# A change to a kernel

A Trainium2 kernel in Tile. Each change is traced through the code before it is run; then its result is given, and at the end why.

## The inputs

From the reference program:

~~~python
kernel_name = 'mk_gnn_preln_d2_gnn_r32_a7c874'
~~~

The reference program's inputs, by name, type and shape:

~~~text
x: float32 [3125, 128]
src: int32 [103125]
dst: int32 [103125]
edge_type_16: int32 [103125]
L0_gnn_W0: float32 [128, 256]
L0_gnn_b0: float32 [256]
L0_gnn_W1: float32 [256, 256]
L0_gnn_b1: float32 [256]
L0_gnn_W2: float32 [256, 256]
L0_gnn_b2: float32 [256]
L0_gnn_W3: float32 [256, 128]
L0_gnn_b3: float32 [128]
L0_gnn_a0: float32 [1]
L0_gnn_a1: float32 [1]
L0_gnn_a2: float32 [1]
L0_gnn_g0: float32 [256]
L0_gnn_beta0: float32 [256]
L0_gnn_g1: float32 [256]
L0_gnn_beta1: float32 [256]
L0_gnn_g2: float32 [256]
L0_gnn_beta2: float32 [256]
L1_gnn_W: float32 [3, 16, 128, 128]
L1_gnn_root: float32 [3, 128, 128]
L1_gnn_bias: float32 [3, 128]
~~~

## The kernel

This version passes the check below. Parts that the changes do not touch are left out, as marked.

~~~python
from contextlib import ExitStack
import math
import concourse.bass as bass
import concourse.tile as tile
from concourse import mybir
from concourse.bass import ds
from concourse.masks import make_identity
from concourse._compat import with_exitstack
F32 = mybir.dt.float32
F16 = mybir.dt.float16
BF = mybir.dt.bfloat16
I32 = mybir.dt.int32
# ... lines 13 to 18 left out
P = 128
# ... lines 20 to 22 left out
NR = 16
D = 128
H = 256
E = 103125
EC = 806
# ... lines 28 to 36 left out
GA, TA, CA = 8, 3, 13
RA = 32 * TA
IA = NB * GA
GR, TR, CR = 64, 18, 7
RR = 7 * TR
# ... lines 42 to 44 left out
GS, TS, CT = 16, 5, 6
def windows(size, tiles):
    found = []
    for k in range(tiles):
        lo = max(n for n in range(size) if 33 * n + 5 * math.sqrt(32 * n) <= P * k)
        hi = min([n for n in range(size) if 33 * (n + 1) - 5 * math.sqrt(32 * (n + 1)) >= P * (k + 1)] + [size - 1])
        found.append((lo, hi))
    return found
def bounds(win, size, tiles):
    lows, highs = {}, {}
    for k, (lo, hi) in enumerate(win):
        highs[lo] = min(highs.get(lo, tiles * P), P * k)
# ... lines 57 to 62 left out
def general(ctx: ExitStack, tc: tile.TileContext, a: dict, out: bass.AP):
# ... lines 64 to 67 left out
    ps_a = ctx.enter_context(tc.tile_pool(name="ps_a", bufs=4, space=PSUM))
# ... lines 69 to 94 left out
    with tc.tile_pool(name="prep", bufs=1) as prep, tc.tile_pool(name="pw", bufs=2) as pw:
# ... lines 96 to 98 left out
        last = E - (P - 1) * EC
        for t, name, fill in ((dst_i, "dst", NP - 1), (src_i, "src", 0), (typ_i, "edge_type_16", 0)):
# ... lines 101 to 103 left out
            nc.sync.dma_start(t[P - 1:, :last], v[(P - 1) * EC:].rearrange("(p j) -> p j", p=1))
# ... lines 105 to 117 left out
        nc.vector.scalar_tensor_tensor(c_f, hi_f, float(NR), typ_i, op0=ALU.mult, op1=ALU.add)
# ... lines 119 to 122 left out
        def bucket(b):
            oh = pw.tile([P, EC], BF, name="oh")
# ... lines 125 to 134 left out
        before = prep.tile([P, P], F32, name="before")
        nc.vector.tensor_scalar(before, iota_f, pidx, None, op0=ALU.is_gt)
# ... lines 137 to 160 left out
        ones_e = prep.tile([P, EC], BF, name="ones_e")
# ... lines 162 to 178 left out
        for j in range(EC):
# ... lines 180 to 185 left out
            scatters.append(s)
# ... lines 187 to 223 left out
    for i in range(3):
        t = row(f"L0_gnn_a{i}", 1)
        nc.scalar.activation(t, t, AF.Sigmoid)
        sig.append(t)
# ... lines 228 to 230 left out
    for i, wd in ((1, H), (2, H), (3, D)):
        t = keep.tile([P, 2, wd], F32, name=f"W{i}")
        nc.scalar.dma_start(t, a[f"L0_gnn_W{i}"].rearrange("(k p) o -> p k o", p=P))
        Wn.append(t)
# ... lines 235 to 375 left out
def index_edges(tc, a, c_d, s_d, h_d, dinv, viol):
    nc = tc.nc
    with ExitStack() as x:
# ... lines 379 to 386 left out
        last = E - (P - 1) * EC
        for t, name, fill, q in ((dst_i, "dst", NP, nc.sync), (src_i, "src", 0, nc.scalar),
                                 (typ_i, "edge_type_16", 0, nc.sync)):
            v = a[name]
            nc.vector.memset(t[96:, last:], fill)
            for p0, p1 in ((0, 112), (112, P - 1)):
                q.dma_start(t[p0:p1, :], v[p0 * EC:p1 * EC].rearrange("(p j) -> p j", j=EC))
            q.dma_start(t[P - 1:, :last], v[(P - 1) * EC:].rearrange("(p j) -> p j", p=1))
# ... lines 395 to 450 left out
        for b in range(NB):
            junk = wk.tile([P, SEG], BF, name="junk")
            nc.vector.tensor_scalar(junk[:, :NSEG], hb, ncol[:, b:b + 1], None, op0=ALU.is_lt, op1=ALU.add,
                                    accum_out=n_seg[:, b:b + 1])
        at = prep.tile([P, NB], F32, name="at")
        nc.vector.tensor_scalar(at, n_seg, -1.0, 0.0, op0=ALU.add, op1=ALU.max)
        nc.vector.tensor_scalar(at, at, float(SEG), None, op0=ALU.mult)
        at_i = prep.tile([P, NB], I32, name="at_i")
        nc.vector.tensor_copy(at_i, at)
        s = prep.tile([P, NB + 1], F32, name="s")
        nc.vector.memset(s, float(E))
        for b in range(NB):
# ... lines 463 to 465 left out
            junk = wk.tile([P, SEG], BF, name="junk")
# ... lines 467 to 470 left out
        nc.vector.tensor_add(s[:, :NB], s[:, :NB], at)
# ... lines 472 to 482 left out
        ok = prep.tile([P, EC], BF, name="ok")
# ... lines 484 to 495 left out
def fits(nc, prep, s_d, viol):
# ... lines 497 to 500 left out
    ok = prep.tile([NGR, wide], BF, name="fit")
# ... lines 502 to 533 left out
def gnn_kernel(ctx: ExitStack, tc: tile.TileContext, a: dict, out: bass.AP):
# ... lines 535 to 546 left out
def regular(ctx: ExitStack, tc: tile.TileContext, a: dict, out: bass.AP, c_d, s_d, h_d, dinv, viol):
# ... lines 548 to 553 left out
    ident_b = keep.tile([P, P], BF, name="ident_b")
    nc.vector.tensor_copy(ident_b, ident)
    ones_b = keep.tile([P, P], BF, name="ones_b")
# ... lines 557 to 582 left out
    with ExitStack() as gx:
# ... lines 584 to 586 left out
        keep3 = ctx.enter_context(tc.tile_pool(name="keep3", bufs=1, side="right"))
        tails = gx.enter_context(ExitStack())
        agt = tails.enter_context(tc.tile_pool(name="agt", bufs=2, side="right"))
        first = gx.enter_context(ExitStack())
        ps_b = gx.enter_context(tc.tile_pool(name="ps_b", bufs=2, space=PSUM))
        ps_a = gx.enter_context(tc.tile_pool(name="ps_a", bufs=4, space=PSUM))
        ps_m = gx.enter_context(tc.tile_pool(name="ps_m", bufs=2, space=PSUM))
        adj_d = [dram.tile([P, NB * 4 * P], BF, name=f"adj_d{q}") for q in range(NQ)]
# ... lines 595 to 597 left out
        x3n = gk.tile([P, NB, 3, H], BF, name="x3a")
        fk = first.enter_context(tc.tile_pool(name="fk", bufs=1))
        x3 = fk.tile([P, NB, 3, D], BF, name="x3")
        v2 = fk.tile([P, CA * RA, 2], F16, name="v2")
        u2 = fk.tile([P, CA * RA, 2], F16, name="u2")
        def gathered_words(pool, rows_, tiles, groups, cols, size):
# ... lines 604 to 624 left out
            at = pool.tile([n, cols], I32, name="at")
            first = s_d[: cols * groups * size].rearrange("(c g e) o -> g c (e o)", c=cols, g=groups)[:, :, 0]
            for k in range(tiles):
                nc.sync.dma_start(at[k * groups:(k + 1) * groups, :], first)
            nc.vector.tensor_scalar(at, at, k_f, None, op0=ALU.add)
            w = pool.tile([n, cols, P], I32, name="w")
            for c in range(cols):
                nc.gpsimd.indirect_dma_start(out=w[:, c, :], out_offset=None, in_=c_d,
                                             in_offset=bass.IndirectOffsetOnAxis(ap=at[:, c:c + 1], axis=0))
# ... lines 634 to 654 left out
        with tc.tile_pool(name="tw", bufs=1) as tw:
            hx = x3n.rearrange("p b s h -> p (b s h)")[:, :2 * NB * D].bitcast(F32).rearrange("p (b d) -> p b d", d=D)
            nc.scalar.dma_start(hx, h_d.rearrange("(b p) d -> p b d", p=P))
            w, at = gathered_words(tw, RA, TA, 32, CA, GA)
            lo_a = tw.tile([RA, 1], F32, name="lo_a")
            for k, (lo, hi) in enumerate(WINA):
# ... lines 661 to 664 left out
            for i in range(3):
# ... lines 666 to 670 left out
                dsig.append(d)
            Wn = []
            for i, (K, wd) in enumerate(((1, H), (2, H), (2, H), (2, D))):
                t = gk.tile([P, K, wd], F32, name=f"W{i}")
                nc.scalar.dma_start(t, a[f"L0_gnn_W{i}"].rearrange("(k p) o -> p k o", p=P))
                Wn.append(t)
# ... lines 677 to 684 left out
            for c in range(0, CA, 5):
# ... lines 686 to 689 left out
                nc.vector.tensor_tensor(rc, dc, at[:, k, None].to_broadcast([RA, n, P]), op=ALU.subtract)
# ... lines 691 to 702 left out
        def hot(pool, numbers, table, width, t0, n, name, room=None, wide=None):
# ... lines 704 to 709 left out
        def aggregate(x3_, adj, q, halves, F, steps=iter(()), pool=agt):
# ... lines 711 to 719 left out
            t = pool.tile([P, halves if pool is not agt else 2, 512], F32, name="at_s")
# ... lines 721 to 726 left out
        def tail_steps(i, q, t, x3n):
            cs = agt.tile([P, 4, H], F32, name="cs")
            for j, b in enumerate(nodes(q)):
# ... lines 730 to 740 left out
            for j, b in enumerate(nodes(q)):
# ... lines 742 to 769 left out
        oneh = first.enter_context(tc.tile_pool(name="oneh", bufs=2))
# ... lines 771 to 783 left out
        before = other_rows()
        for q in range(NQ):
            adj = ap_.tile([P, NB, 4 * P], BF, name="adj")
            for jj, j in enumerate(nodes(q)):
                for g8 in range(0, 16, 8):
                    t0 = (j // 2) * RA + 16 * (j % 2) + g8
                    hot_v = [hot(oneh, iota_k, v2, ((hi + 1 - lo) * NB + 1) // 2 * 2, t0 + 32 * k, 8, f"ov{k}")
                             for k, (lo, hi) in enumerate(WINA)]
                    hot_u = [hot(oneh, iota_k, u2, P, t0 + 32 * k, 8, f"ou{k}") for k in range(TA)]
                    next(before, None)
                    for g in range(0, 8, 2):
                        pb = ps_b.tile([P, 512], F32, name="p_b")
                        for gg in range(2):
                            for k, (lo, hi) in enumerate(WINA):
                                nc.tensor.matmul(pb[:, gg * IA + lo * NB:gg * IA + (hi + 1) * NB], hot_u[k][:, g + gg, :],
                                                 hot_v[k][:, g + gg, :(hi + 1 - lo) * NB], start=(gg == 0 and k == 0),
                                                 stop=(gg == 1 and k == TA - 1), skip_group_check=True)
                        n0 = jj * P + (g8 + g) * GA
                        nc.scalar.copy(adj[:, :, n0:n0 + 2 * GA].rearrange("p i (h n) -> p i h n", h=2),
                                       pb[:, :2 * IA].rearrange("p (h n i) -> p i h n", h=2, n=GA))
# ... lines 804 to 812 left out
        first.close()
        late = gx.enter_context(ExitStack())
        lp = late.enter_context(tc.tile_pool(name="late", bufs=1))
        x3_ = lp.tile([P, NB, 3, H], BF, name="x3b")
        slots_d = dram.tile([4, NB * CT, P], F16, name="slots_d")
        key_s = keep3.tile([P, 4, NB, CT, 2], F16, name="key_s")
        key_x = keep3.tile([P, NB, 2], F16, name="key_x")
        src_x = keep3.tile([P, 4], I32, name="src_x")
        codes_d = dram.tile([NB, P], F16, name="codes_d")
        flag2 = keep3.tile([1, 1], I32, name="flag2")
        def slot_tiles():
            NT = TS * NB
# ... lines 825 to 827 left out
            with tc.tile_pool(name="sc", bufs=1) as sc, tc.tile_pool(name="sw", bufs=1) as sw:
# ... lines 829 to 845 left out
                at = sc.tile([NT, 4], I32, name="at")
                rows_s = s_d[: NB * P].rearrange("(b p) o -> b (p o)", p=P)
                for k in range(TS):
                    nc.sync.dma_start(at[k * NB:(k + 1) * NB, :], rows_s[:, 0:4 * GS:GS])
                nc.vector.tensor_scalar(at, at, k_f, None, op0=ALU.add)
                s5 = sc.tile([NB, 5], I32, name="s5")
                nc.sync.dma_start(s5, rows_s[:, 0:5 * GS:GS])
# ... lines 853 to 864 left out
                for q in range(4):
                    fe = sw.tile([P, 6, NT], F32, name="fe")
                    with tc.tile_pool(name="sr", bufs=1) as sr:
                        w = sr.tile([NT, P], I32, name="w")
                        nc.gpsimd.indirect_dma_start(out=w, out_offset=None, in_=c_d,
                                                     in_offset=bass.IndirectOffsetOnAxis(ap=at[:, q:q + 1], axis=0))
# ... lines 871 to 880 left out
                        nc.vector.tensor_scalar(rel, rel, b_f, float(q * GS), op0=ALU.subtract, op1=ALU.subtract)
                        nc.vector.tensor_scalar(v, rel, float(GS), None, op0=ALU.is_lt)
# ... lines 883 to 911 left out
                    with tc.tile_pool(name="si", bufs=1) as si, tc.tile_pool(name="sp", bufs=2) as sp:
# ... lines 913 to 917 left out
                        cell = hot(si, iota_k, c2, NB - 1, 0, NT, "cell")
# ... lines 919 to 952 left out
                    nc.tensor.matmul(pt[:, :NT], below, exh, start=True, stop=False, skip_group_check=True)
                    nc.tensor.matmul(pt[:, :NT], ones_h, pst, start=False, stop=True, skip_group_check=True)
                    nc.tensor.matmul(pt[:, NT:NT + NB], ones_h, exn, start=False, stop=True, skip_group_check=True)
# ... lines 956 to 965 left out
                    nc.vector.scalar_tensor_tensor(tm, til, -float(CT), ex, op0=ALU.add, op1=ALU.mult)
                    nc.vector.tensor_sub(til, til, tm)
                    yield
                    with tc.tile_pool(name="su", bufs=1) as su, tc.tile_pool(name="sv", bufs=3) as sv:
# ... lines 970 to 981 left out
                        for k in range(TS):
                            for t0, n in ((k * NB, 13), (k * NB + 13, 12)):
                                u = hot(sv, iota_k, at2, P, t0, n, "u", 13)
                                for t in range(t0, t0 + n):
                                    b = t % NB
                                    nc.tensor.matmul(po[:, b * 15:(b + 1) * 15], u[:, t - t0, :], F[:, t, :],
                                                     start=(t == 0), stop=(t == NT - 1), skip_group_check=True)
                        sl = su.tile([P, NB, CT], F32, name="sl")
                        pv = po[:, :NB * 15].rearrange("p (b f) -> p b f", f=15)
                        nc.vector.tensor_scalar(sl, pv[:, :, 0:12:2], -1.0, None, op0=ALU.add)
                        nc.vector.tensor_scalar(key_s[:, q, :, :, :],
                                                pv[:, :, 1:12:2][:, :, :, None].to_broadcast([P, NB, CT, 2]), -1.0, None,
                                                op0=ALU.add)
                        nc.vector.tensor_add(xf, xf, pv[:, :, 12:15])
                        if q:
                            nc.vector.tensor_scalar(xk, pv[:, :, 13], 0.0, float(q * GS * NR), op0=ALU.is_gt, op1=ALU.mult)
# ... lines 998 to 1002 left out
                        for h, (r0, n) in enumerate(((0, 72), (72, 78))):
# ... lines 1004 to 1009 left out
                so = ends.enter_context(tc.tile_pool(name="so", bufs=1))
# ... lines 1011 to 1023 left out
                at = so.tile([P, NB], F32, name="at_o")
                nc.vector.tensor_tensor(at, pt[:, :NB], over, op=ALU.mult)
                nc.vector.tensor_scalar(xk, at, float(SP), None, op0=ALU.is_ge, op1=ALU.add, accum_out=viol[:, 13:14])
# ... lines 1027 to 1030 left out
                nc.vector.tensor_add(at, at, pl)
# ... lines 1032 to 1034 left out
                nc.vector.scalar_tensor_tensor(xk, at, 257.0, code, op0=ALU.add, op1=ALU.subtract)
# ... lines 1036 to 1038 left out
                nc.vector.scalar_tensor_tensor(at, at, 1.0, over, op0=ALU.add, op1=ALU.mult)
                at2 = so.tile([P, NB, 2], F16, name="at_o2")
                nc.vector.tensor_scalar(at2, at[:, :, None].to_broadcast([P, NB, 2]), -1.0, None, op0=ALU.add)
                fo = so.tile([P, NB, 2], F16, name="fo")
                nc.vector.tensor_copy(fo, xf[:, :, 0:3:2])
                uo = hot(so, iota_k, at2, P, 0, NB, "uo")
                yield
                pt = ps_b.tile([P, 512], F32, name="p_b")
                for b in range(NB):
                    o = b // SB * 2
                    nc.tensor.matmul(pt[:, o:o + 2], uo[:, b, :], fo[:, b, :], start=(b == 0), stop=(b == NB - 1),
                                     skip_group_check=True)
# ... lines 1051 to 1054 left out
                nc.vector.tensor_scalar(src_x, xs, -1.0, 0.0, op0=ALU.add, op1=ALU.max)
# ... lines 1056 to 1071 left out
        def stream(q):
            adj = ap_.tile([P, NB, 4 * P], BF, name="adj")
# ... lines 1074 to 1088 left out
        def relation_tiles():
            with tc.tile_pool(name="tr", bufs=1) as tr:
                rel2 = tr.tile([P, CR * RR, 2], F16, name="rel2")
                typ2 = tr.tile([P, CR * RR, 2], F16, name="typ2")
                with tc.tile_pool(name="trw", bufs=1) as tw:
                    w, at = gathered_words(tw, RR, TR, 7, CR, GR)
                    yield
                    rel, d_i = relative(tw, w, at)
# ... lines 1097 to 1117 left out
                with tc.tile_pool(name="trc", bufs=1) as tw, tc.tile_pool(name="trh", bufs=2) as th:
# ... lines 1119 to 1123 left out
                    for c in range(CR):
                        for k in range(TR):
                            for g in range(7 * c, 7 * c + 7):
                                seen.setdefault((g // 32, g % 4), []).append((c, k, g))
                    ends = {v[i]: i for v in seen.values() for i in (0, -1)}
                    for c in range(CR):
                        for k0 in range(0, TR, 6):
                            t0 = c * RR + k0 * 7
                            wd = (max(WIN[k][1] - WIN[k][0] for k in range(k0, k0 + 6)) + 2) // 2 * 2
                            hr = hot(th, iota_k, rel2, wd, t0, 42, "hr", wide=18)
                            ht = hot(th, iota_k, typ2, NR, t0, 42, "ht")
                            for t in range(42):
# ... lines 1136 to 1138 left out
                                nc.tensor.matmul(pc[g // 32][o:o + NR, n0 + lo:n0 + hi + 1], ht[:, t, :],
                                                 hr[:, t, :hi + 1 - lo], start=ends.get((c, k, g)) == 0,
                                                 stop=ends.get((c, k, g)) == -1, skip_group_check=True)
# ... lines 1142 to 1148 left out
                        yield
                    wt = tw.tile([GR, 13 * 4, NR], F32, name="wt")
                    for c0 in range(0, 13, 4):
                        n = min(4, 13 - c0)
                        pt = ps_b.tile([P, 512], F32, name="p_b")
                        for c in range(n):
                            nc.tensor.transpose(pt[:GR, c * P:(c + 1) * P], wi[:, c0 + c, :], ident)
                        nc.scalar.copy(wt[:, 4 * c0:4 * (c0 + n), :],
                                       pt[:GR, :n * P].rearrange("p (g r) -> p g r", r=32)[:, :, :NR])
                    nc.sync.dma_start(winv_d[:NGR * GR, :].rearrange("(g n) r -> n g r", n=GR), wt[:, :NGR, :])
                    yield
        xT = keep2.tile([P, NB * P], F32, name="xT")
        X = keep2.tile([P, NB, 3, D], BF, name="X")
        tabs = [dram.tile([NP, 3 * D], BF, name=f"tab{i}") for i in range(2)]
        def store(b, X, table):
            nc.sync.dma_start(table[b * P:(b + 1) * P, :], X[:, b, :, :].rearrange("p s d -> p (s d)"))
        def first_rows(blocks):
            for b in blocks:
                h = wk.tile([P, D], F32, name="hr")
                normed(h, x_sb[:, b, :], b)
                nc.vector.tensor_scalar_max(h, h, 0.0)
                pt = ps_m.tile([P, 512], F32, name="p_m")
                nc.tensor.transpose(pt[:, :P], h, ident)
                nc.scalar.copy(xT[:, b * P:(b + 1) * P], pt[:, :P])
                split(X[:, b, :, :], h, D)
                store(b, X, tabs[0])
        def slots(pool, b):
            sr = pool.tile([P, 4, CT * P], F16, name="sr")
            nc.sync.dma_start(sr, slots_d[:, b * CT:(b + 1) * CT, :].rearrange("q j s -> q (j s)")[None, :, :]
                              .to_broadcast([P, 4, CT * P]))
            cv = pool.tile([P, P], F16, name="cv")
            nc.sync.dma_start(cv, codes_d[b:b + 1, :].to_broadcast([P, P]))
            return sr, cv
        begin = slots(keep2, NB - 1)
        x3 = x3n
        a3 = gx.enter_context(tc.tile_pool(name="a3", bufs=2, side="right"))
        steps = relation_tiles()
        next(steps)
        def residual(q, t):
            pt = ps_m.tile([P, 512], F32, name="p_m")
            b0, n = nodes(q)[0], len(nodes(q))
            for j in range(n):
                nc.tensor.transpose(pt[:, j * P:(j + 1) * P], t[:, 0, j * P:(j + 1) * P], ident)
            nc.vector.tensor_tensor(x_sb[:, b0:b0 + n, :], x_sb[:, b0:b0 + n, :],
                                    rows["b3"][:, None, :].to_broadcast([P, n, D]), op=ALU.add)
            for j, b in enumerate(nodes(q)):
                nc.vector.scalar_tensor_tensor(x_sb[:, b, :], pt[:, j * P:(j + 1) * P], dinv[:, b:b + 1],
                                               x_sb[:, b, :], op0=ALU.mult, op1=ALU.add)
                stats(x_sb[:, b, :], b)
            deviations(b0, b0 + n)
        def between(q, t):
            if q:
                residual(q - 1, t)
                yield
            next(steps, None)
            yield
            if q:
                first_rows(nodes(q - 1)[:2])
                yield
            next(steps, None)
            yield
            if q:
                first_rows(nodes(q - 1)[2:])
                yield
        t = None
        for q in range(NQ):
            other = between(q, t)
            t = aggregate(x3, stream(q), q, 1, D, other, a3)
            for _ in other:
                pass
        for _ in steps:
            pass
        residual(NQ - 1, t)
        first_rows(nodes(NQ - 1))
    touched = [[k for k, (lo, hi) in enumerate(WIN) if lo < 32 * h + 32 and hi >= 32 * h] for h in range(2)]
    def rgcn_mixed(X):
        with ExitStack() as rx:
            wts = rx.enter_context(tc.tile_pool(name="wts", bufs=2))
            xp = rx.enter_context(tc.tile_pool(name="xp", bufs=1))
            edge = rx.enter_context(tc.tile_pool(name="edge", bufs=20))
# ... lines 1229 to 1234 stand in the diff
            wvp = rx.enter_context(tc.tile_pool(name="wvp", bufs=3))
            srp = rx.enter_context(tc.tile_pool(name="srp", bufs=2))
            ps_g = rx.enter_context(tc.tile_pool(name="ps_g", bufs=4, space=PSUM))
            ps_a = rx.enter_context(tc.tile_pool(name="ps_a3", bufs=2, space=PSUM))
            ps_p = rx.enter_context(tc.tile_pool(name="ps_p", bufs=1, space=PSUM))
            ps_m = rx.enter_context(tc.tile_pool(name="ps_m3", bufs=1, space=PSUM))
            pid = rx.enter_context(tc.tile_pool(name="pid", bufs=1)).tile([P, 2], F16, name="pid")
# ... lines 1242 to 1248 stand in the diff
                t = wvp.tile([P, GR * NR], F32, name="wv")
                nc.sync.dma_start(t, winv_d[g * GR:(g + 1) * GR, :].rearrange("n r -> (n r)")[None, :]
                                  .to_broadcast([P, GR * NR]))
                return t
            order = [NB - 1] + list(range(NB - 1))
            coming = [(*begin, [weights(2 * order[0])])]
            def layer(l, X, Xn, todo, late_s):
                table, after = tabs[l % 2], tabs[(l + 1) % 2]
                W = wts.tile([P, NR, D], F32, name="Wr")
                nc.scalar.dma_start(W, a["L1_gnn_W"][l].rearrange("r d o -> d r o"))
                root = wts.tile([P, D], F32, name="root")
                nc.scalar.dma_start(root, a["L1_gnn_root"][l])
                bias = wts.tile([P, 1], F32, name="bias")
                nc.scalar.dma_start(bias, a["L1_gnn_bias"][l].rearrange("(p o) -> p o", o=1))
                gs = None
                def scaled(gs, p, wv, n0):
                    nc.vector.tensor_tensor(gs[:, :, n0:n0 + 32].rearrange("p r n -> p n r"),
                                            p.rearrange("p (n r) -> p n r", r=NR),
                                            wv.rearrange("p (n r) -> p n r", r=NR), op=ALU.mult)
                def gather(pool, at, name):
                    m = pool.tile([P, 3, D], BF, name=name)
                    nc.gpsimd.indirect_dma_start(
                        out=m.rearrange("p s d -> p (s d)"), out_offset=None, in_=table,
                        in_offset=bass.IndirectOffsetOnAxis(ap=at, axis=0))
                    return m
                def project(b0, b1, gs):
                    n, o = min(b1 * P, NGR * GR) - b0 * P, b0 % 2 * P
                    po = ps_m.tile([P, 512], F32, name="p_m")
                    nc.tensor.matmul(po[:, :n], root, xT[:, b0 * P:b0 * P + n], start=True, stop=False)
                    for r in range(NR):
                        nc.tensor.matmul(po[:, :n], W[:, r, :], gs[:, r, o:o + n], start=False, stop=(r == NR - 1))
                    nc.scalar.activation(xT[:, b0 * P:b0 * P + n], po[:, :n], AF.Relu if l < 2 else AF.Identity,
                                         bias=bias)
                def rows_out(b):
                    for m in (min(P, NGR * GR - b * P),):
                        pt = ps_m.tile([P, 512], F32, name="p_m")
                        nc.tensor.transpose(pt[:m, :P], xT[:, b * P:b * P + m], ident)
                        h = wk.tile([P, D], F32, name="hr")
                        if l < 2:
                            if m < P:
                                nc.vector.memset(h, 0.0)
                                nc.vector.tensor_copy(h[:m, :], pt[:m, :P])
                                split(Xn[:, b, :, :], h, D)
                            else:
                                nc.scalar.copy(Xn[:, b, 0, :], pt[:, :P])
                                nc.vector.tensor_sub(h, pt[:, :P], Xn[:, b, 0, :])
                                nc.scalar.copy(Xn[:, b, 1, :], h)
                                nc.vector.tensor_sub(Xn[:, b, 2, :], h, Xn[:, b, 1, :])
                            store(b, Xn, after)
                        else:
                            n1 = min(P, N - b * P)
                            nc.vector.tensor_add(h[:n1, :], pt[:n1, :P], x_sb[:n1, b, :])
                            nc.sync.dma_start(out[b * P:b * P + n1, :], h[:n1, :])
                for at, b in enumerate(order):
                    sr, cv, wv = coming.pop()
                    g, two = 2 * b + 1, 2 * b + 1 < NGR
                    if b % 2 == 0:
                        gs = agg.tile([P, NR, 2 * P], F32, name="gs")
                    t0 = (g // 7) * RR + g % 7
                    GV = gp.tile([P, 3, P], BF, name="GV")
                    nc.vector.tensor_tensor(GV.rearrange("p k (c w) -> p k c w", w=2),
                                            cv.rearrange("p (c w) -> p c w", w=2)[:, None, :, :]
                                            .to_broadcast([P, 3, P // 2, 2]),
                                            pid3[:, :, None, :].to_broadcast([P, 3, P // 2, 2]), op=ALU.is_equal)
                    mV = mp.tile([P, 3 * D], BF, name="mV")
                    msgs = [gather(edge, src_t[:, t0 + 7 * k:t0 + 7 * k + 1], "msg") for k in range(TR if two else 0)]
                    pa, k = None, 0
                    GQ, S, Sx, pb = {}, {}, {}, {}
                    first = at == 0
                    seq = sorted(range(4 * CT), key=lambda t: first and t % CT == CT - 1)
                    S5 = None
                    plan = plans.get(at, plans[None])
# ... lines 1321 to 1327 stand in the diff
                                sr[:, :, (CT - 1) * P:].rearrange("p q (c w) -> p q c w", w=2),
                                pid[:, None, None, :].to_broadcast([P, 4, P // 2, 2]), op=ALU.is_equal)
                            S5 = selp.tile([P, 6, 17 * NR], BF, name="sel")
                            nc.vector.tensor_tensor(
                                S5[:, :4, :GS * NR].rearrange("p j (c w) -> p j c w", w=2),
                                iota_k[:, :GS * NR].rearrange("p (c w) -> p c w", w=2)[:, None, :, :]
                                .to_broadcast([P, 4, GS * NR // 2, 2]),
                                key_s[:, :, b, CT - 1, None, :].to_broadcast([P, 4, GS * NR // 2, 2]), op=ALU.is_equal)
                        for q in range(4):
                            if CT * q not in tiles:
                                continue
                            if first and q > 1:
                                for f in late_s:
                                    f()
                                late_s.clear()
                            G = gp.tile([P, CT * P], BF, name="G")
                            nc.vector.tensor_tensor(G.rearrange("p (c w) -> p c w", w=2),
                                                    sr[:, q, :].rearrange("p (c w) -> p c w", w=2),
                                                    pid[:, None, :].to_broadcast([P, CT * P // 2, 2]), op=ALU.is_equal)
                            S[q] = hotp.tile([P, CT, GS * NR], BF, name="S")
                            nc.vector.tensor_tensor(
                                S[q].rearrange("p j (c w) -> p j c w", w=2),
                                iota_k[:, :GS * NR].rearrange("p (c w) -> p c w", w=2)[:, None, :, :]
# ... lines 1351 to 1357 stand in the diff
                                    key_x[:, b, None, :].to_broadcast([P, 256, 2]), op=ALU.is_equal)
                            GQ[q] = G
                        m = mp.tile([P, 4, 3 * D], BF, name="m")
                        for t in tiles:
                            pg = ps_g.tile([P, 512], F32, name="p_g")
                            for c in range(4):
                                o = 32 * c
                                i = 4 * (t % CT) + c
                                w = GQ[t // CT][:, i * 32:(i + 1) * 32]
                                if S5 is not None:
                                    w = GQ[4][:, t // CT * P + o:t // CT * P + o + 32]
                                nc.tensor.matmul(pg[o:o + 32, :3 * D], w,
                                                 X[:, i, :, :].rearrange("p s d -> p (s d)"), start=True, stop=True)
                            nc.scalar.copy(m[:, tiles.index(t), :], pg[:, :3 * D])
# ... lines 1372 to 1378 stand in the diff
                                coming.append(loads(order[(at + 1) % NB]))
                        for _ in range(plan[batch] if two else 0):
                                if k % 6 == 0:
                                    n6 = max(WIN[j][1] - WIN[j][0] + 1 for j in range(k, k + 6)) * NR
                                    s6 = selp.tile([P, 6, 17 * NR], BF, name="sel")
                                    nc.vector.tensor_tensor(
                                        s6[:, :, :n6].rearrange("p j (c w) -> p j c w", w=2),
                                        iota_k[:, :n6].rearrange("p (c w) -> p c w", w=2)[:, None, :, :]
                                        .to_broadcast([P, 6, n6 // 2, 2]),
                                        key2[:, t0 + 7 * k:t0 + 7 * k + 36:7, None, :].to_broadcast([P, 6, n6 // 2, 2]),
                                        op=ALU.is_equal)
                                if k == 0:
                                    pa = [ps_a.tile([P, 512], F32, name="p_a") for _ in range(2)]
                                lo, hi = WIN[k]
                                for h in range(2):
                                    if k not in touched[h]:
                                        continue
                                    a0, a1 = max(lo, 32 * h), min(hi + 1, 32 * h + 32)
                                    for i in range(3):
                                        nc.tensor.matmul(
                                            pa[h][:, (a0 - 32 * h) * NR:(a1 - 32 * h) * NR], msgs[k][:, i, :],
                                            s6[:, k % 6, (a0 - lo) * NR:(a1 - lo) * NR],
                                            start=(k == touched[h][0] and i == 0),
                                            stop=(k == touched[h][-1] and i == 2), skip_group_check=True)
                                k += 1
                                if k == TR:
                                    for h in range(2):
                                        scaled(gs, pa[h], wv[1][:, h * 512:(h + 1) * 512], b % 2 * P + GR + 32 * h)
                        def rest_rows(mV=mV, GV=GV, b=b):
                            pg = ps_g.tile([P, 512], F32, name="p_g")
                            rows3 = [X[:, b, :, :], X[:, NB - 1, :, :], others[b // SB]]
                            for i in range(3):
# ... lines 1411 to 1417 stand in the diff
                        for pair in sorted({t // 12 for t in tiles}):
                            if pair not in pb:
                                pb[pair] = (ps_a.tile([P, 512], F32, name="p_a") if first else
# ... lines 1421 to 1436 stand in the diff
                                                     skip_group_check=True)
                                scaled(gs, pb[pair], wv[0][:, pair * 512:(pair + 1) * 512], b % 2 * P + 32 * pair)
                            if 1 in done and (b % 2 or b >= NB - 3):
                                b0 = b if b >= NB - 3 else b - 1
                                todo.append(lambda: None)
# ... lines 1442 to 1447 stand in the diff
            for l in range(3):
                layer(l, X, Xn, todo, late_s)
                X, Xn = Xn, X
            for f in late_s:
                f()
            for f in todo:
                f()
    _, (odd,) = nc.values_load_multi_w_load_instructions(
        flag2[0:1, 0:1], min_val=0, max_val=1, skip_runtime_bounds_check_because="a minimum with 1")
    with tc.If(odd == 0) as cmp:
        rgcn_mixed(X)
    with cmp.Else():
        general(tc, a, out)
_INS = ['x', 'src', 'dst', 'edge_type_16', 'L0_gnn_W0', 'L0_gnn_b0', 'L0_gnn_W1', 'L0_gnn_b1', 'L0_gnn_W2',
        'L0_gnn_b2', 'L0_gnn_W3', 'L0_gnn_b3', 'L0_gnn_a0', 'L0_gnn_a1', 'L0_gnn_a2', 'L0_gnn_g0',
        'L0_gnn_beta0', 'L0_gnn_g1', 'L0_gnn_beta1', 'L0_gnn_g2', 'L0_gnn_beta2', 'L1_gnn_W', 'L1_gnn_root',
        'L1_gnn_bias']
def kernel(**inputs):
    import numpy as _np
    import concourse.bacc as _bacc
    from concourse.bass_utils import run_bass_kernel_spmd as _run
    nc = _bacc.Bacc("TRN2", target_bir_lowering=False, num_devices=1)
    arrays, aps = {}, {}
    for name in _INS:
        v = _np.ascontiguousarray(inputs[name])
        arrays[f"in_{name}_dram"] = v
        aps[name] = nc.dram_tensor(f"in_{name}_dram", v.shape, mybir.dt.from_np(v.dtype), kind="ExternalInput").ap()
    out = nc.dram_tensor("out_0_dram", (N, D), F32, kind="ExternalOutput").ap()
    with tile.TileContext(nc) as tc:
        gnn_kernel(tc, aps, out)
    r = _run(nc, [arrays], core_ids=[0])
    return r.results[0]["out_0_dram"]
~~~

## The check

Each version is built for the chip and then run in the instruction-level simulator with its race detector on. The run must end, and the outputs must be finite and agree with the reference within bounds. A version can fail by a data race, a semaphore race, a deadlock, NaN or inf, wrong values, a read of memory that it has not written, or a refusal by the build. The simulator fills memory that was never written with NaN and refuses most reads of bytes that still belong to an earlier tile. Tile gives a tile its slot at its first write; tiles of one tag take their slots in the order in which the code first writes them, while other ready work may be reordered; a deadlock over slots is found when the kernel is built. The race detector takes semaphore waits and drains, with what follows from them, as order. Queue order serves between TensorE's matmuls and transposes, except in the row-tile case below; on another engine it does not order a compute instruction's write after an earlier compute instruction's read, whatever the distance. It also counts as data races, when nothing orders them, two engines on one PSUM bank and 32-partition quadrant, reads included; two matmuls from different row tiles of one tiling mode into one bank and quadrant; and two Pool instructions in which different Q7 cores both read or both write the same 16 partitions, the cores being counted from each operand's start partition. A wait on an engine's compute instruction covers its earlier compute instructions. Most reads of SBUF or PSUM bytes last written under another tensor's name are refused, padding included.

## Change 1, to the kernel above

~~~diff
--- before.py
+++ after.py
@@ -1229,6 +1229,7 @@
             rest = rx.enter_context(tc.tile_pool(name="rest", bufs=4))
             selp = rx.enter_context(tc.tile_pool(name="selp", bufs=3))
             hotp = rx.enter_context(tc.tile_pool(name="hotp", bufs=2))
+            hotx = rx.enter_context(tc.tile_pool(name="hotx", bufs=3))
             gp = rx.enter_context(tc.tile_pool(name="gp", bufs=2))
             mp = rx.enter_context(tc.tile_pool(name="mp", bufs=2))
             agg = rx.enter_context(tc.tile_pool(name="agg", bufs=1))
@@ -1242,7 +1243,7 @@
             iota(nc, pid, [[0, 2]], 1)
             pid3 = xp.tile([P, 3, 2], F16, name="pid3")
             iota(nc, pid3, [[P, 3], [0, 2]], 1)
-            plans = {1: (0, 2, 4, 4, 4, 4), 2: (3, 4, 4, 4, 3, 0), None: (4, 4, 4, 3, 3, 0)}
+            plans = {1: (0, 0, 4, 5, 5, 4), 2: (3, 4, 4, 4, 3, 0), None: (4, 4, 4, 3, 3, 0)}
             def loads(b):
                 return *slots(srp, b), [weights(2 * b)]
             def weights(g):
@@ -1321,7 +1322,7 @@
                     for batch in range(6):
                         tiles = seq[4 * batch:4 * batch + 4]
                         if first and batch == 5:
-                            others = [gather(rest, src_x[:, i:i + 1], "mx") for i in range(4)]
+                            others = {i: gather(rest, src_x[:, i:i + 1], "mx") for i in (3, 0, 1, 2)}
                             GQ[4] = gp.tile([P, CT * P], BF, name="G")
                             nc.vector.tensor_tensor(
                                 GQ[4][:, :4 * P].rearrange("p (q c w) -> p q c w", q=4, w=2),
@@ -1351,7 +1352,7 @@
                                 .to_broadcast([P, CT, GS * NR // 2, 2]),
                                 key_s[:, q, b, :, None, :].to_broadcast([P, CT, GS * NR // 2, 2]), op=ALU.is_equal)
                             if q % 2:
-                                Sx[q // 2] = hotp.tile([P, 512], BF, name="Sx")
+                                Sx[q // 2] = hotx.tile([P, 512], BF, name="Sx")
                                 nc.vector.tensor_tensor(
                                     Sx[q // 2].rearrange("p (c w) -> p c w", w=2),
                                     iota_k[:, q // 2 * 512:(q // 2 + 1) * 512].rearrange("p (c w) -> p c w", w=2),
@@ -1372,7 +1373,7 @@
                         for f in late_s:
                             f()
                         late_s.clear()
-                        if batch == 0:
+                        if batch == (1 if at == 1 else 0):
                             if two:
                                 wv.append(weights(g))
                             if at + 1 < NB or l < 2:
@@ -1411,7 +1412,7 @@
                                 nc.tensor.matmul(pg[:, :3 * D], GV[:, i, :], rows3[i].rearrange("p s d -> p (s d)"),
                                                  start=(i == 0), stop=(i == 2))
                             nc.scalar.copy(mV, pg[:, :3 * D])
-                        if batch == 0 and not first:
+                        if batch == (2 if at == 1 else 0) and not first:
                             rest_rows()
                         if todo:
                             todo.pop(0)()
@@ -1421,16 +1422,7 @@
                                             ps_p.tile([P, 512], F32, name="p_p"))
                         done = [pair for pair in range(2) if max(seq.index(t) for t in range(12 * pair, 12 * pair + 12))
                                 // 4 == batch]
-                        def spread(pb=dict(pb), m=m, S=dict(S), S5=S5, b=b, gs=gs, wv=wv, Sx=dict(Sx), mV=mV,
-                                   tiles=tiles, done=done, rest_rows=rest_rows if first and batch == 5 else None):
-                            if rest_rows is not None:
-                                rest_rows()
-                            for n, t in enumerate(tiles):
-                                o = t // CT % 2 * GS * NR
-                                hot = S[t // CT][:, t % CT, :] if S5 is None else S5[:, t // CT, :GS * NR]
-                                for i in range(3):
-                                    nc.tensor.matmul(pb[t // 12][:, o:o + GS * NR], m[:, n, i * D:(i + 1) * D], hot,
-                                                     start=(t % 12 == 0 and i == 0), stop=False, skip_group_check=True)
+                        def finish(pb=dict(pb), b=b, gs=gs, wv=wv, Sx=dict(Sx), mV=mV, done=done):
                             for pair in done:
                                 for i in range(3):
                                     nc.tensor.matmul(pb[pair], mV[:, i * D:(i + 1) * D], Sx[pair], start=False, stop=(i == 2),
@@ -1442,6 +1434,21 @@
                                 todo.append(lambda: project(b0, b + 1, gs))
                                 for b1 in range(b0, b + 1):
                                     todo.append(lambda b1=b1: rows_out(b1))
+                        def last(rest_rows=rest_rows, finish=finish):
+                            rest_rows()
+                            finish()
+                        def spread(pb=dict(pb), m=m, S=dict(S), S5=S5, tiles=tiles, finish=finish,
+                                   last=last if first and batch == 5 else None):
+                            for n, t in enumerate(tiles):
+                                o = t // CT % 2 * GS * NR
+                                hot = S[t // CT][:, t % CT, :] if S5 is None else S5[:, t // CT, :GS * NR]
+                                for i in range(3):
+                                    nc.tensor.matmul(pb[t // 12][:, o:o + GS * NR], m[:, n, i * D:(i + 1) * D], hot,
+                                                     start=(t % 12 == 0 and i == 0), stop=False, skip_group_check=True)
+                            if last is not None:
+                                todo.insert(0, lambda: late_s.append(last))
+                            else:
+                                finish()
                         late_s.append(spread)
             Xn = xp.tile([P, NB, 3, D], BF, name="Xn")
             todo, late_s = [], []
~~~

### Trace

1. The hunks in order.
 - A pool `hotx` with `bufs=3` is added.
 - `plans[1]` becomes `(0, 0, 4, 5, 5, 4)`.
 - `others` becomes a dict, gathered in the order 3, 0, 1, 2 (pool `rest`, tag `mx`).
 - `Sx` moves from `hotp` to `hotx`.
 - At `at == 1`, `weights(g)` and `loads(...)` move from batch 0 to batch 1 (`wvp`, `srp`).
 - At `at == 1`, `rest_rows()` moves from batch 0 to batch 2 (`GV`, `mV`, a `p_g` bank).
 - `spread` is split into `finish`, `last` and `spread`. For block 0, batch 5, `last` is put into `late_s` through `todo`.

2. When does `last` run? At `at=0`, batch 5, `late_s = [spread5]`. At `at=1`, batch 0, `for f in late_s` runs spread5, which issues its matmuls and does `todo.insert(0, ...)`. `late_s.clear()` follows. `todo.pop(0)()` then runs the inserted lambda, so `last` enters `late_s`, and spread of batch 0 is appended behind it. At batch 1 the list is `[last, spread0]`. The insertion happens before the clear and the append after it, so `last` is not lost. `at=0` is never the layer's final block, so the closing drains never meet it. It runs exactly once per layer.

3. Does `last` capture the right objects? `rest_rows` has defaults `mV=mV, GV=GV, b=b`. `finish` has defaults for `pb, b, gs, wv, Sx, mV, done`. For block 0, `seq` puts tiles 5, 11, 17, 23 at indices 20 to 23, so both pairs are done at batch 5, and `pb` and `Sx` hold both keys by then. `project(b0, b + 1, gs)` takes `gs` from the default, the old tile. `others` is read from the layer's scope and is reassigned only in the first block. All captures hold.

4. PSUM tag `p_a`, `bufs=2`. Block 0 takes both slots for `pb[0]` and `pb[1]`. Their last reads are the two `scaled` calls in `finish`, at `at=1` batch 1. Could `pa` of block 1 be written before that? `plan[0] = plan[1] = 0`, so `k == 0` comes at batch 2. The reads stand before the next writes in program order, so no slot cycle forms. The old plan with 2 in batch 1 no longer applies. Counts: 4+5+5+4 = 18 = `TR`, and k reaches 18 in batch 5, where `wv[1]` has existed since batch 1.
 Tag `p_p`, `bufs=1`: block 1's `pb[0]` is first written in spread0, at batch 1. The preceding `p_p` tile belongs to an earlier layer and was scaled at `at=0` batch 0.

5. Accumulation flags. Block 0's pair banks get `start` at tiles 0 and 12. Spread5 adds with start False, then `last` adds `mV` times `Sx` over all 512 columns with `stop` at i=2. Only these matmuls write those banks between start and stop: `p_g`, `p_m` and `p_p` tiles hold other banks. The Trainium skill's PSUM page states that a start clears bits only in its own bank and quadrants, so the partial sums survive the delay.

6. Tag `gs`, `agg` with `bufs=1`. Block 0 has b = NB-1 = 24 and block 1 has b = 0, both even, so block 1 uses a new tile on the same slot. Is the old one read by `project` before the new first write? `last` at batch 1 appends `None`, `project`, `rows_out(24)`. Batch 1 pops `None` and batch 2 pops `project`. The new tile's first write comes from `finish` of pair 0: tile 11 is at index 11, 11 // 4 = 2, so it is done in batch 2 and run at the head of batch 3. `project` precedes it by one batch. This holds only if `todo` has no leftovers: block 23 of the previous layer pushes three entries at `at=0` batch 0, popped in batches 0, 1, 2. Block 24 itself pushes only in `last`. `todo` is therefore empty when the insertion comes. The margin is narrow but sufficient.

7. `mV`, `mp`, two slots. Block 0's `mV` is written in `last` (batch 1), block 1's in `rest_rows()` at batch 2, block 2's at its batch 0. The third needs block 0's slot, last read by `finish` in `last`. Block 1's `mV` is read by `finish` at batch 3, after its write at batch 2. `finish` of batches 0 and 1 has an empty `done`, so no unwritten `mV` is read.
 `GV`, two slots: block 1's is written before block 0's is read, in a different slot. Block 2's write follows both reads.

8. `Sx`, three slots. In batch 1 of block 1, `Sx[0]` is written by code ahead of the `late_s` loop, while both of block 0's tiles still await `last`. That makes three live tiles, exactly `bufs=3`. The next, `Sx[1]` at batch 4 (tile 18), takes block 0's `Sx[0]`, read at batch 1. At the layer boundary, block 23's `Sx[1]` is read at `at=0` batch 0, before block 0's `Sx[0]` (tile 6, index 5, batch 1).

9. `wv`, three slots. Entering block 1 in layers 1 and 2 the slots hold one older tile, block 0's, and block 1's first. Batch 1 runs `late_s` first, then `weights(g)` takes the older tile's slot and `loads(order[2])` takes block 0's, whose last reads are the `scaled` calls in `last`, just issued. Moving the loads to batch 1 keeps this order; left in batch 0 the write would precede the read. `coming.append` still comes before block 2's `coming.pop()`. `sr` and `cv` rotate over two slots with block 0 on `keep2`, and block 2's take the second.

10. `others`: keys 0 to 3 are all present, and `others[b // SB]` indexes the same tiles. Is `table` ready? The gathers sit in batch 5, as before; stores of the previous layer are issued by batch 2. The next layer's gathers overwrite slots whose last `rest_rows` read was in the prior layer. `S` and `G` in `hotp` and `gp` are untouched; `S5` is read by spread5 at `at=1` batch 0, before the `sel` tiles of batches 2, 3 and 4 rotate over three slots.

11. `X` and `Xn`: `rest_rows` of block 0 reads `X` of the same layer, and this layer's `rows_out` writes `Xn`. `xT` columns of block 24 are read and rewritten by `project`, one batch later than before, with `rows_out(24)` at batch 3. Block 1 pushes nothing (b = 0 is even and below NB-3), so no queue piles up.

12. Space: `Sx` is 512 bf16 = 1 KiB; two buffers become three, a growth of 1 KiB per partition. The full total cannot be formed from the printed lines.

13. Weighing. Operands, engines and shapes are unchanged; only order and one pool differ. The riskiest access is the first write of block 1's `gs` at batch 3 against `project`'s read of block 0's, closed by the pop of `project` in batch 2. Second is the third `Sx`, closed by `bufs=3`. What remains is the unprinted SBUF total with 1 KiB more. The forecast is that the version builds, runs and agrees with the reference.

Verdict before the run: it passes the check (chance of passing: 88 in 100).

### Result

The version passed the check. It also gave the right result on a Trainium2 chip.

## Why change 1 passed

A near version read memory that it had not written, or went out of bounds:

~~~text
RuntimeError: Attempt to read data for sbuf tensor Xn_11416 (id: 1183) accessed memory that's potentially conflicting with
  - x3a_543 (line 598, id: 146)
~~~

From that version to this one:

~~~diff
--- before.py
+++ after.py
@@ -1423,17 +1423,5 @@
                         done = [pair for pair in range(2) if max(seq.index(t) for t in range(12 * pair, 12 * pair + 12))
                                 // 4 == batch]
-                        def spread(pb=dict(pb), m=m, S=dict(S), S5=S5, b=b, gs=gs, wv=wv, Sx=dict(Sx), mV=mV,
-                                   tiles=tiles, done=done, rest_rows=rest_rows if first and batch == 5 else None):
-                            for n, t in enumerate(tiles):
-                                o = t // CT % 2 * GS * NR
-                                hot = S[t // CT][:, t % CT, :] if S5 is None else S5[:, t // CT, :GS * NR]
-                                for i in range(3):
-                                    nc.tensor.matmul(pb[t // 12][:, o:o + GS * NR], m[:, n, i * D:(i + 1) * D], hot,
-                                                     start=(t % 12 == 0 and i == 0), stop=False, skip_group_check=True)
-                            if done and rest_rows is not None:
-                                todo.insert(0, lambda: late_s.append(lambda: (rest_rows(), finish())))
-                            else:
-                                finish()
-                        def finish(pb=pb, b=b, gs=gs, wv=wv, Sx=Sx, mV=mV, done=done):
+                        def finish(pb=dict(pb), b=b, gs=gs, wv=wv, Sx=dict(Sx), mV=mV, done=done):
                             for pair in done:
                                 for i in range(3):
@@ -1447,4 +1435,19 @@
                                 for b1 in range(b0, b + 1):
                                     todo.append(lambda b1=b1: rows_out(b1))
+                        def last(rest_rows=rest_rows, finish=finish):
+                            rest_rows()
+                            finish()
+                        def spread(pb=dict(pb), m=m, S=dict(S), S5=S5, tiles=tiles, finish=finish,
+                                   last=last if first and batch == 5 else None):
+                            for n, t in enumerate(tiles):
+                                o = t // CT % 2 * GS * NR
+                                hot = S[t // CT][:, t % CT, :] if S5 is None else S5[:, t // CT, :GS * NR]
+                                for i in range(3):
+                                    nc.tensor.matmul(pb[t // 12][:, o:o + GS * NR], m[:, n, i * D:(i + 1) * D], hot,
+                                                     start=(t % 12 == 0 and i == 0), stop=False, skip_group_check=True)
+                            if last is not None:
+                                todo.insert(0, lambda: late_s.append(last))
+                            else:
+                                finish()
                         late_s.append(spread)
             Xn = xp.tile([P, NB, 3, D], BF, name="Xn")
~~~

The riskiest place is the postponed end of block 0. Its `finish` adds `mV` times `Sx`, calls `scaled`, and queues `project` and `rows_out(24)`, the calls that fill `Xn[:, 24]`. It runs at `at == 1`, batch 1, after `finish` has been rebound in block 1's batch 0.

`def last(rest_rows=rest_rows, finish=finish)` binds block 0's function when it is defined, and `todo.insert(0, lambda: late_s.append(last))` sits in a `spread` that holds `last` as a default.

The near version queued `lambda: (rest_rows(), finish())`. There `rest_rows` was a default, but `finish` was looked up in `layer` at call time. The `late_s` loop of batch 1 precedes that batch's `def finish`, so the name meant block 1's batch 0 function, whose `done` is empty. Block 0's sums were never finished and row block 24 was never produced. The next layer, with `X, Xn = Xn, X`, reads it through `rows3`'s `X[:, NB - 1, :, :]`; those bytes still belonged to `x3a`, as the message says. The message names the two tensors but not the read, so that read is the likely one.

Ordinary calls survived there, because each `spread` ran before the next `def finish`. The deciding rule, Python's late binding of closures, comes from the code.

The trace in hindsight. Steps 2, 3 and 6 carried the pass: `last` runs once, with block 0's objects, and `project` is popped a batch before the new `gs` is written. Step 3 lists the defaults of `rest_rows` and `finish` but never the `finish=finish` of `last`, the line the near version lacked.

Step 9, "with block 0 on `keep2`", is true of layer 0 only. `begin` feeds the first block; in layers 1 and 2 block 0's `sr` and `cv` come from `loads(order[(at + 1) % NB])` in `srp`, so block 2's take block 0's slot, last read for block 0's selections.

The result settles the unformed SBUF total of step 12 and the thin `gs` margin.

To carry over. When a change postpones a call past the next rebinding of a function defined in a loop, check that each name in the postponed function or lambda that is rebound before the call is bound before that, here by default argument, and that the outputs it queues still get written.
